# Redistribution of softmax normalization and transposed-attention copies among the Pool, vector and scalar engines

A Trainium2 kernel in raw Bass, reviewed for correctness before it was run.

## The reference

~~~python
import numpy as np
import jax
import jax.numpy as jnp
def _softmax(x, axis=-1):
    return jax.nn.softmax(x, axis=axis)
def _gelu(x):
    return jax.nn.gelu(x, approximate=True)
def _silu(x):
    return jax.nn.silu(x)
def _sigmoid(x):
    return jax.nn.sigmoid(x)
def _layernorm(x, axis=-1, eps=1e-05):
    m = jnp.mean(x, axis=axis, keepdims=True)
    v = jnp.var(x, axis=axis, keepdims=True)
    return (x - m) / jnp.sqrt(v + eps)
def _scatter_add(tgt, idx, src, axis=0):
    return tgt.at[idx].add(src)
def _segment_sum(src, seg, n):
    return jax.ops.segment_sum(src, seg, n)
kernel_name = 'mk_conv_seq_d1_conv_nchw256_r4_248427'
def setup_inputs(seed: int=0):
    np.random.seed(seed)
    _w = jnp.asarray
    def _rec_inputs():
        import jax
        import jax.numpy as jnp
        _gk = jax.random.key(seed)
        x = 7.22e-05 + 1 * jax.random.normal(jax.random.fold_in(_gk, 1), (8, 64, 16, 16), jnp.float32)
        return x
    x = _rec_inputs()
    def _L0_conv_setup():
        import jax, jax.numpy as jnp
        import numpy as np
        EPS = 1e-05
        GROUPS = 32
        def group_norm(x, w, b):
            B, C, H, W = x.shape
            g = GROUPS
            xr = x.reshape(B, g, C // g, H * W)
            mean = xr.mean(axis=(2, 3), keepdims=True)
            var = xr.var(axis=(2, 3), keepdims=True)
            h = ((xr - mean) / jnp.sqrt(var + EPS)).reshape(B, C, H, W)
            return h * w[None, :, None, None] + b[None, :, None, None]
        key = jax.random.key(seed)
        ks = jax.random.split(key, 7)
        B, C, H, W = (8, 64, 16, 16)
        d = C // 8
        x = jax.random.normal(ks[0], (B, C, H, W), dtype=jnp.float32)
        norm_w = 1.0 + 0.1 * jax.random.normal(ks[1], (C,), dtype=jnp.float32)
        norm_b = 0.1 * jax.random.normal(ks[2], (C,), dtype=jnp.float32)
        s = 1.0 / np.sqrt(C)
        Wq = jax.random.normal(ks[3], (d, C), dtype=jnp.float32) * s
        Wk = jax.random.normal(ks[4], (d, C), dtype=jnp.float32) * s
        Wv = jax.random.normal(ks[5], (C, C), dtype=jnp.float32) * s
        Wproj = jax.random.normal(ks[6], (C, C), dtype=jnp.float32) * s
        gamma = jnp.full((1,), 0.5, dtype=jnp.float32)
        return {'x': x, 'norm_w': norm_w, 'norm_b': norm_b, 'Wq': Wq, 'Wk': Wk, 'Wv': Wv, 'Wproj': Wproj, 'gamma': gamma}
    _L0_conv_all = _L0_conv_setup()
    _L0_conv_in = {k: v for k, v in _L0_conv_all.items() if k in ('norm_w', 'norm_b', 'Wq', 'Wk', 'Wv', 'Wproj', 'gamma')}
    del _L0_conv_all
    return {'x': x, 'L0_conv_norm_w': _L0_conv_in['norm_w'], 'L0_conv_norm_b': _L0_conv_in['norm_b'], 'L0_conv_Wq': _L0_conv_in['Wq'], 'L0_conv_Wk': _L0_conv_in['Wk'], 'L0_conv_Wv': _L0_conv_in['Wv'], 'L0_conv_Wproj': _L0_conv_in['Wproj'], 'L0_conv_gamma': _L0_conv_in['gamma']}
def reference(x, L0_conv_norm_w, L0_conv_norm_b, L0_conv_Wq, L0_conv_Wk, L0_conv_Wv, L0_conv_Wproj, L0_conv_gamma):
    import jax
    import jax.numpy as jnp
    def _L0_conv_ref(x, norm_w, norm_b, Wq, Wk, Wv, Wproj, gamma):
        import jax, jax.numpy as jnp
        import numpy as np
        EPS = 1e-05
        GROUPS = 32
        def group_norm(x, w, b):
            B, C, H, W = x.shape
            g = GROUPS
            xr = x.reshape(B, g, C // g, H * W)
            mean = xr.mean(axis=(2, 3), keepdims=True)
            var = xr.var(axis=(2, 3), keepdims=True)
            h = ((xr - mean) / jnp.sqrt(var + EPS)).reshape(B, C, H, W)
            return h * w[None, :, None, None] + b[None, :, None, None]
        B, C, H, W = x.shape
        N = H * W
        h = group_norm(x, norm_w, norm_b)
        hf = h.reshape(B, C, N)
        d = Wq.shape[0]
        q = jnp.einsum('dc,bcn->bnd', Wq, hf)
        k = jnp.einsum('dc,bcn->bdn', Wk, hf)
        v = jnp.einsum('oc,bcn->bno', Wv, hf)
        scale = d ** (-0.5)
        attn = jax.nn.softmax(jnp.einsum('bnd,bdm->bnm', q, k) * scale, axis=-1)
        out = jnp.einsum('bnm,bmo->bno', attn, v)
        out = out.transpose(0, 2, 1).reshape(B, C, H, W)
        proj = jnp.einsum('oc,bchw->bohw', Wproj, out)
        return x + gamma[0] * proj
    def _gn(v, G=32, eps=1e-05):
        B_, C_, H_, W_ = v.shape
        g = v.reshape(B_, G, C_ // G, H_, W_)
        m = jnp.mean(g, axis=(2, 3, 4), keepdims=True)
        s = jnp.var(g, axis=(2, 3, 4), keepdims=True)
        return ((g - m) / jnp.sqrt(s + eps)).reshape(v.shape)
    def _ln_c(v, eps=1e-06):
        m = jnp.mean(v, axis=1, keepdims=True)
        s = jnp.var(v, axis=1, keepdims=True)
        return (v - m) / jnp.sqrt(s + eps)
    def _ln_t(v, eps=1e-05):
        m = jnp.mean(v, axis=-1, keepdims=True)
        s = jnp.var(v, axis=-1, keepdims=True)
        return (v - m) / jnp.sqrt(s + eps)
    def _to_tokens(v):
        B_, C_, H_, W_ = v.shape
        return v.reshape(B_, C_, H_ * W_).transpose(0, 2, 1)
    def _from_tokens(t, like):
        B_, C_, H_, W_ = like.shape
        return t.transpose(0, 2, 1).reshape(B_, C_, H_, W_)
    x = _L0_conv_ref(x, L0_conv_norm_w, L0_conv_norm_b, L0_conv_Wq, L0_conv_Wk, L0_conv_Wv, L0_conv_Wproj, L0_conv_gamma)
    return x
_drawn_inputs = setup_inputs
def setup_inputs(seed=0):
    import zlib
    import numpy as np
    out = dict(_drawn_inputs(seed))
    spreads = {}
    factors = {'L0_conv_norm_w': 2.878}
    for name, (base, spread) in spreads.items():
        noise = np.random.default_rng([zlib.crc32(name.encode()), seed]).standard_normal(out[name].shape)
        drawn = base * np.exp(spread * noise) if base else spread * noise
        out[name] = jnp.asarray(drawn.astype(out[name].dtype))
    for name, factor in factors.items():
        out[name] = (out[name] * factor).astype(out[name].dtype)
    return out
~~~

## The kernel before

This version passed the check below.

~~~python
from contextlib import ExitStack
import concourse.bass as bass
from concourse import mybir
ALU = mybir.AluOpType
ACT = mybir.ActivationFunctionType
AX_X = mybir.AxisListType.X
F32 = mybir.dt.float32
F32R = mybir.dt.float32r
BF16 = mybir.dt.bfloat16
B, C, HH, WW = 8, 64, 16, 16
N = HH * WW
GROUPS = 32
CPG = C // GROUPS
D = C // 8
EPS = 1e-5
SCALE = float(D) ** -0.5
P = 128
PAIRS = B // 2
QUADS = B // 4
PARTS = 4
ROWS = PARTS * D
NH = N // P
NORM_W, NORM_B, GAMMA, QMASK, KMASK = range(5)
WQ = KMASK + 1
WK = WQ + 2 * ROWS
WV = WK + 2 * ROWS
WPROJ = WV + P
PACK_COLS = WPROJ + P
NORMED_BY_POOL = ()
COPIED_BY_DVE = (1,4)
WARM = (3968, 768, 896, 384)
def build_attention(nc, x, pack, out):
    x_pairs = x.rearrange("(j s) c n -> j (s c) n", s=2)
    out_pairs = out.rearrange("(j s) c n -> j (s c) n", s=2)
    with ExitStack() as ctx:
        def sb(name, shape, dt=F32):
            return ctx.enter_context(nc.sbuf_tensor(name, shape, dt))
        def bank(name):
            return ctx.enter_context(nc.psum_tensor(name, [P, 512], F32))
        def sem(name):
            return ctx.enter_context(nc.semaphore(name))
        X = sb("X", [P, PAIRS, N])
        par = sb("par", [P, PACK_COLS])
        zeros = sb("zeros", [P, 512], BF16)
        neg_half_g = sb("neg_half_g", [P, P])
        ident = sb("ident", [P, P])
        exponent = sb("exponent", [P, 2])
        warm_exp = sb("warm_exp", [P, 1])
        stats = sb("stats", [P, PAIRS, 6])
        mv = sb("mv", [P, PAIRS, 2])
        dev = sb("dev", [P, PAIRS])
        dev2 = sb("dev2", [P, PAIRS])
        var = sb("var", [P, PAIRS])
        neg_mean = sb("neg_mean", [P, PAIRS])
        rstd = sb("rstd", [P, PAIRS])
        mul = sb("mul", [P, PAIRS])
        XC = sb("XC", [P, PAIRS, N])
        H = sb("H", [P, PAIRS, N])
        WU = sb("WU", [P, P])
        QKhi = sb("QKhi", [P, QUADS, 2 * N], F32R)
        Qs = sb("Qs", [P, QUADS, N], F32R)
        Ks = sb("Ks", [P, QUADS, N], F32R)
        WQS = sb("WQS", [P, 2 * ROWS])
        U = sb("U", [P, PAIRS, NH, P])
        negmax = sb("negmax", [P, B, NH])
        den = sb("den", [P, B, NH])
        rec = sb("rec", [P, B, NH])
        E = sb("E", [P, B, NH, N])
        A = sb("A", [P, B, NH, N])
        AT = sb("AT", [P, B, NH, N])
        Y = sb("Y", [P, PAIRS, N])
        bank_t = [bank("t0"), bank("t1")]
        bank_q, bank_k = bank_t
        bank_s = [bank(f"s{i}") for i in range(4)]
        bank_u = bank("bank_u")
        bank_o = bank("bank_o")
        bank_gn = [bank_s[3], bank_s[2]]
        bank_m = bank_o
        last = PAIRS - 1
        outputs = [(p, slice(0, N), (bank_o, bank_u)[p % 2]) for p in range(last)]
        outputs += [(last, slice(0, P), bank_u), (last, slice(P, N), bank_o)]
        x_in = [sem(f"x_in{j}") for j in range(PAIRS)]
        par_in = sem("par_in")
        zeros_set, neg_g_set, ident_set = sem("zeros_set"), sem("neg_g_set"), sem("ident_set")
        exponent_set, wq_scaled, pool_chain = sem("exponent_set"), sem("wq_scaled"), sem("pool_chain")
        stats_done, mv_done, group_stats = sem("stats_done"), sem("mv_done"), sem("group_stats")
        dev_done, dev2_done, var_done, neg_mean_done = sem("dev_done"), sem("dev2_done"), sem("var_done"), sem("neg_mean_done")
        rstd_done, mul_done = sem("rstd_done"), sem("mul_done")
        center_even, center_odd = sem("center_even"), sem("center_odd")
        h_even, h_act = sem("h_even"), sem("h_act")
        wu_ready, wu_kept = sem("wu_ready"), sem("wu_kept")
        qk_ready, qk_high, qk_stacked = sem("qk_ready"), sem("qk_high"), sem("qk_stacked")
        u_ready, u_kept = sem("u_ready"), sem("u_kept")
        s_ready, max_done, exp_done = sem("s_ready"), sem("max_done"), sem("exp_done")
        rec_done, normed = sem("rec_done"), [sem("normed0"), sem("normed1")]
        turned, at_even, at_odd = sem("turned"), sem("at_even"), sem("at_odd")
        pv_ready = sem("pv_ready")
        y_done, y_out = sem("y_done"), sem("y_out")
        block = ctx.enter_context(nc.Block())
        @block.sync
        def _(sp):
            for j in (0, 2):
                sp.dma_start(X[:, j, :], x_pairs[j]).then_inc(x_in[j], 16)
            for j in range(last):
                sp.wait_ge(y_done, j + 1)
                sp.dma_start(out_pairs[j], Y[:, j, :]).then_inc(y_out, 16)
            for h in range(NH):
                tokens = slice(h * P, (h + 1) * P)
                sp.wait_ge(y_done, PAIRS + h)
                sp.dma_start(out_pairs[last][:, tokens], Y[:, last, tokens]).then_inc(y_out, 16)
            sp.wait_ge(y_out, 16 * (last + NH))
        @block.gpsimd
        def _(pool):
            nc.gpsimd.memset(ident[:], 0.0).then_inc(pool_chain, 1)
            nc.gpsimd.memset(neg_half_g[:], -1.0 / CPG).then_inc(pool_chain, 1)
            pool.wait_ge(pool_chain, 1)
            nc.gpsimd.affine_select(out=ident[:], in_=ident[:], compare_op=ALU.not_equal, fill=1.0, base=0,
                                    pattern=[[-1, P]], channel_multiplier=1).then_inc(ident_set, 1)
            blocks = neg_half_g[:].rearrange("p (g c) -> p g c", c=CPG)
            pool.wait_ge(pool_chain, 2)
            nc.gpsimd.affine_select(out=blocks, in_=blocks, compare_op=ALU.is_ge, fill=0.0, base=0,
                                    pattern=[[-CPG, P // CPG], [0, CPG]], channel_multiplier=1).then_inc(pool_chain, 1)
            pool.wait_ge(pool_chain, 3)
            nc.gpsimd.affine_select(out=blocks, in_=blocks, compare_op=ALU.is_ge, fill=0.0, base=CPG - 1,
                                    pattern=[[CPG, P // CPG], [0, CPG]], channel_multiplier=-1).then_inc(neg_g_set, 1)
            nc.gpsimd.memset(exponent[:], -0.5).then_inc(exponent_set, 1)
            pool.wait_ge(exponent_set, 1)
            for q in range(QUADS):
                two = slice(2 * q, 2 * q + 2)
                pool.wait_ge(var_done, q + 1)
                nc.gpsimd.tensor_tensor(rstd[:, two], var[:, two], exponent[:], ALU.pow).then_inc(rstd_done, 1)
                if q == 0:
                    pool.wait_ge(par_in, 16)
                    nc.gpsimd.tensor_scalar(WQS[:], par[:, WQ:WQ + 2 * ROWS], SCALE, None,
                                            ALU.mult).then_inc(wq_scaled, 1)
            pool.wait_ge(mul_done, 2)
            pool.wait_ge(center_even, 2)
            nc.gpsimd.tensor_scalar(H[:, 2, :], XC[:, 2, :], mul[:, 2:3], par[:, NORM_B:NORM_B + 1], ALU.mult,
                                    ALU.add).then_inc(h_even, 1)
            for b, h in NORMED_BY_POOL:
                pool.wait_ge(rec_done, b + 1)
                nc.gpsimd.tensor_scalar(A[:, b, h, :], E[:, b, h, :], rec[:, b, h:h + 1], None,
                                        ALU.mult).then_inc(normed[h], 1)
        @block.scalar
        def _(act):
            for j in (1, 3):
                act.dma_start(X[:, j, :], x_pairs[j]).then_inc(x_in[j], 16)
            act.dma_start(par[:], pack).then_inc(par_in, 16)
            act.wait_ge(zeros_set, 1)
            nc.scalar.activation(warm_exp[:], zeros[:, 0:1], ACT.Exp)
            def keep_high(q, t):
                act.wait_ge(qk_ready, 2 * q + t + 1)
                nc.scalar.copy(QKhi[:, q, t * N:(t + 1) * N], (bank_q, bank_k)[t][:, 0:N]).then_inc(qk_high, 1)
            def norm_odd(q):
                j = 2 * q + 1
                act.wait_ge(mul_done, q + 1)
                act.wait_ge(center_odd, q + 1)
                act.wait_ge(par_in, 16)
                nc.scalar.activation(H[:, j, :], XC[:, j, :], ACT.Identity, bias=par[:, NORM_B:NORM_B + 1],
                                     scale=mul[:, j:j + 1]).then_inc(h_act, 1)
            def center(q):
                j = 2 * q + 1
                act.wait_ge(x_in[j], 16)
                act.wait_ge(neg_mean_done, q + 1)
                nc.scalar.activation(XC[:, j, :], X[:, j, :], ACT.Identity,
                                     bias=neg_mean[:, j:j + 1]).then_inc(center_odd, 1)
            def keep_u(q):
                act.wait_ge(u_ready, q + 1)
                nc.scalar.copy(U[:, 2 * q:2 * q + 2, :, :].rearrange("p j h c -> p (j h c)"), bank_u[:]).then_inc(u_kept, 1)
            def exps(b):
                act.wait_ge(max_done, b + 1)
                for h in range(NH):
                    nc.scalar.activation(E[:, b, h, :], bank_s[b % 4][:, h * N:(h + 1) * N], ACT.Exp,
                                         bias=negmax[:, b, h:h + 1], accum_out=den[:, b, h:h + 1]).then_inc(exp_done, 1)
            def keep_turned(b):
                act.wait_ge(turned, b + 1)
                nc.scalar.copy(AT[:, b, :, :].rearrange("p m n -> p (m n)"),
                               bank_t[b % 2][:]).then_inc((at_even, at_odd)[b % 2], 1)
            def keep_wu():
                act.wait_ge(wu_ready, 1)
                nc.scalar.activation(WU[:], bank_m[:, 0:P], ACT.Copy,
                                     scale=par[:, GAMMA:GAMMA + 1]).then_inc(wu_kept, 1)
            center(0)
            keep_wu()
            norm_odd(0)
            center(1)
            keep_high(0, 0)
            keep_high(0, 1)
            norm_odd(1)
            keep_u(0)
            exps(0)
            exps(1)
            keep_u(1)
            for b in range(2, B):
                exps(b)
                if b - 2 not in COPIED_BY_DVE:
                    keep_turned(b - 2)
            keep_turned(B - 2)
        @block.vector
        def _(dve):
            nc.vector.memset(zeros[:], 0.0).then_inc(zeros_set, 1)
            def channel_stats(j):
                dve.wait_ge(x_in[j], 16)
                nc.vector.bn_stats(stats[:, j, :], X[:, j, :]).then_inc(stats_done, 1)
            def channel_mean_var(j):
                dve.wait_ge(stats_done, j + 1)
                nc.vector.bn_aggr(mv[:, j, :], stats[:, j, :]).then_inc(mv_done, 1)
            def of_quad(q):
                return slice(2 * q, 2 * q + 2), bank_gn[q][:, 0:4].rearrange("p (j t) -> p t j", t=2)
            def group_deviation(q):
                two, neg = of_quad(q)
                dve.wait_ge(group_stats, q + 1)
                nc.vector.tensor_tensor(dev[:, two], neg[:, 0, :], mv[:, two, 0], ALU.add).then_inc(dev_done, 1)
                nc.vector.tensor_copy(neg_mean[:, two], neg[:, 0, :]).then_inc(neg_mean_done, 1)
                dve.wait_ge(dev_done, q + 1)
                nc.vector.tensor_tensor(dev2[:, two], dev[:, two], dev[:, two], ALU.mult).then_inc(dev2_done, 1)
            def group_var(q):
                two, neg = of_quad(q)
                dve.wait_ge(dev2_done, q + 1)
                nc.vector.scalar_tensor_tensor(out=var[:, two], in0=dev2[:, two], scalar=EPS, in1=neg[:, 1, :],
                                               op0=ALU.add, op1=ALU.subtract).then_inc(var_done, 1)
            def center(q):
                j = 2 * q
                dve.wait_ge(neg_mean_done, q + 1)
                nc.vector.tensor_scalar(XC[:, j, :], X[:, j, :], neg_mean[:, j:j + 1], None,
                                        ALU.add).then_inc(center_even, 1)
            def factor(q):
                two = slice(2 * q, 2 * q + 2)
                if q == 0:
                    dve.wait_ge(par_in, 16)
                dve.wait_ge(rstd_done, q + 1)
                nc.vector.tensor_scalar(mul[:, two], rstd[:, two], par[:, NORM_W:NORM_W + 1], None,
                                        ALU.mult).then_inc(mul_done, 1)
            def norm_first():
                dve.wait_ge(center_even, 1)
                dve.wait_ge(mul_done, 1)
                nc.vector.tensor_scalar(H[:, 0, :], XC[:, 0, :], mul[:, 0:1], par[:, NORM_B:NORM_B + 1], ALU.mult,
                                        ALU.add).then_inc(h_even, 1)
            def keep_high(q, t):
                dve.wait_ge(qk_ready, 2 * q + t + 1)
                nc.vector.tensor_copy(QKhi[:, q, t * N:(t + 1) * N], (bank_q, bank_k)[t][:, 0:N]).then_inc(qk_high, 1)
            def stack(q, t):
                dst, src, mask = ((Qs, bank_q, QMASK), (Ks, bank_k, KMASK))[t]
                dve.wait_ge(qk_high, 2 * q + t + 1)
                nc.vector.scalar_tensor_tensor(out=dst[:, q, :], in0=QKhi[:, q, t * N:(t + 1) * N].bitcast(F32),
                                               scalar=par[:, mask:mask + 1], in1=src[:, 0:N],
                                               op0=ALU.mult, op1=ALU.add).then_inc(qk_stacked, 1)
            def row_max(b):
                dve.wait_ge(s_ready, b + 1)
                nc.vector.tensor_reduce(negmax[:, b, :], bank_s[b % 4][:].rearrange("p (h m) -> p h m", h=NH),
                                        AX_X, ALU.max, negate=True).then_inc(max_done, 1)
            def reciprocal(b):
                dve.wait_ge(exp_done, NH * (b + 1))
                nc.vector.reciprocal(rec[:, b, :], den[:, b, :]).then_inc(rec_done, 1)
            def normalize(b):
                dve.wait_ge(rec_done, b + 1)
                for h in range(NH):
                    if (b, h) not in NORMED_BY_POOL:
                        nc.vector.tensor_scalar(A[:, b, h, :], E[:, b, h, :], rec[:, b, h:h + 1], None,
                                                ALU.mult).then_inc(normed[h], 1)
            def keep_turned(b):
                dve.wait_ge(turned, b + 1)
                nc.vector.tensor_copy(AT[:, b, :, :].rearrange("p m n -> p (m n)"), bank_t[b % 2][:]).then_inc((at_even, at_odd)[b % 2], 1)
            def residual(n):
                p, tokens, bank = outputs[n]
                dve.wait_ge(pv_ready, n + 1)
                nc.vector.tensor_tensor(Y[:, p, tokens], bank[:, tokens], X[:, p, tokens],
                                        ALU.add).then_inc(y_done, 1)
            channel_stats(0)
            channel_stats(1)
            channel_mean_var(0)
            channel_mean_var(1)
            channel_stats(2)
            group_deviation(0)
            group_var(0)
            center(0)
            channel_stats(3)
            channel_mean_var(2)
            channel_mean_var(3)
            factor(0)
            norm_first()
            group_deviation(1)
            group_var(1)
            center(1)
            factor(1)
            stack(0, 0)
            stack(0, 1)
            row_max(0)
            row_max(1)
            keep_high(1, 0)
            keep_high(1, 1)
            stack(1, 0)
            stack(1, 1)
            for b in range(B):
                reciprocal(b)
                if b + 2 < B:
                    row_max(b + 2)
                normalize(b)
                if b - 1 in COPIED_BY_DVE:
                    keep_turned(b - 1)
                if b % 2 == 1 and b >= 5:
                    residual(b // 2 - 2)
            keep_turned(B - 1)
            residual(last - 1)
            for h in range(NH):
                residual(last + h)
        @block.tensor
        def _(pe):
            pe.wait_ge(zeros_set, 1)
            def keep_warm(stage, bank):
                left = WARM[stage]
                while left > 0:
                    n = min(left, 512)
                    nc.tensor.matmul(bank[:, 0:n], zeros[:, 0:P], zeros[:, 0:n], start=True, stop=True)
                    left -= n
            def weights_u():
                pe.wait_ge(par_in, 16)
                nc.tensor.matmul(bank_m[:, 0:P], par[:, WV:WV + P], par[:, WPROJ:WPROJ + P], start=True,
                                 stop=True).then_inc(wu_ready, 1)
            def group_stats_of(q):
                if q == 0:
                    pe.wait_ge(neg_g_set, 1)
                pe.wait_ge(mv_done, 2 * q + 2)
                nc.tensor.matmul(bank_gn[q][:, 0:4], neg_half_g[:],
                                 mv[:, 2 * q:2 * q + 2, :].rearrange("p j t -> p (j t)"), start=True,
                                 stop=True).then_inc(group_stats, 1)
            def project_qk(q):
                if q == 0:
                    pe.wait_ge(wq_scaled, 1)
                pe.wait_ge(h_even, q + 1)
                pe.wait_ge(h_act, q + 1)
                if q >= 1:
                    pe.wait_ge(qk_stacked, 2 * q)
                for dst, w in ((bank_q, WQS[:]), (bank_k, par[:, WK:WK + 2 * ROWS])):
                    for i, j in enumerate((2 * q, 2 * q + 1)):
                        mm = nc.tensor.matmul(dst[2 * ROWS * i:2 * ROWS * (i + 1), 0:N], w, H[:, j, :], start=True, stop=True)
                    mm.then_inc(qk_ready, 1)
            def project_u(q):
                if q == 0:
                    pe.wait_ge(wu_kept, 1)
                else:
                    pe.wait_ge(u_kept, q)
                for i, j in enumerate((2 * q, 2 * q + 1)):
                    for h in range(NH):
                        k = (i * NH + h) * P
                        mm = nc.tensor.matmul(bank_u[:, k:k + P], H[:, j, h * P:(h + 1) * P], WU[:], start=True,
                                              stop=True)
                mm.then_inc(u_ready, 1)
            def scores_by_query(p):
                if p % 2 == 0:
                    pe.wait_ge(qk_stacked, p + 2)
                for b in (2 * p, 2 * p + 1):
                    if p >= 2:
                        pe.wait_ge(exp_done, NH * (b - 3))
                    r = ROWS * (b % 4)
                    for h in range(NH):
                        mm = nc.tensor.matmul(bank_s[b % 4][:, h * N:(h + 1) * N],
                                              Qs[r:r + ROWS, b // 4, h * P:(h + 1) * P], Ks[r:r + ROWS, b // 4, :],
                                              start=True, stop=True)
                    mm.then_inc(s_ready, 1)
            def turn_attention(b):
                if b == 0:
                    pe.wait_ge(ident_set, 1)
                    pe.wait_ge(qk_stacked, 2 * QUADS)
                if b >= 2:
                    pe.wait_ge((at_even, at_odd)[b % 2], b // 2)
                for h in range(NH):
                    pe.wait_ge(normed[h], b + 1)
                    for m in range(NH):
                        mm = nc.tensor.transpose(bank_t[b % 2][:, m * N + h * P:m * N + (h + 1) * P],
                                                 A[:, b, h, m * P:(m + 1) * P], ident[:])
                mm.then_inc(turned, 1)
            def weigh_values(n):
                p, tokens, bank = outputs[n]
                pe.wait_ge(at_even, p + 1)
                pe.wait_ge(at_odd, p + 1)
                if p % 2 == 0:
                    pe.wait_ge(u_kept, p // 2 + 1)
                if n == 0:
                    pe.wait_ge(wu_kept, 1)
                if n == 1:
                    pe.wait_ge(u_kept, QUADS)
                if n >= 2:
                    pe.wait_ge(y_done, n - 1)
                for m in range(NH):
                    for i in range(2):
                        mm = nc.tensor.matmul(bank[i * C:(i + 1) * C, tokens], U[:, p, m, i * C:(i + 1) * C],
                                              AT[:, 2 * p + i, m, tokens], start=(m == 0), stop=(m == NH - 1))
                mm.then_inc(pv_ready, 1)
            keep_warm(0, bank_s[0])
            group_stats_of(0)
            keep_warm(1, bank_s[0])
            weights_u()
            keep_warm(2, bank_s[0])
            group_stats_of(1)
            keep_warm(3, bank_s[0])
            project_qk(0)
            project_u(0)
            scores_by_query(0)
            project_qk(1)
            project_u(1)
            scores_by_query(1)
            for p in range(PAIRS):
                if p + 2 < PAIRS:
                    scores_by_query(p + 2)
                turn_attention(2 * p)
                if p == last:
                    turn_attention(2 * p + 1)
                if p >= 1:
                    weigh_values(p - 1)
                if p < last:
                    turn_attention(2 * p + 1)
            for h in range(NH):
                weigh_values(last + h)
def pack_parameters(norm_w, norm_b, Wq, Wk, Wv, Wproj, gamma, np):
    pack = np.zeros((P, PACK_COLS), np.float32)
    part = (np.arange(P) % ROWS) // D
    pack[:, QMASK] = np.where(part >= 2, -1.0, 0.0)
    pack[:, KMASK] = np.where(part % 2 == 1, -1.0, 0.0)
    for s in range(2):
        rows = slice(s * C, (s + 1) * C)
        pack[rows, NORM_W], pack[rows, NORM_B] = norm_w, norm_b
        for part in range(PARTS):
            k = s * ROWS + part * D
            pack[rows, WQ + k:WQ + k + D] = Wq.T
            pack[rows, WK + k:WK + k + D] = Wk.T
        pack[rows, WV + s * C:WV + (s + 1) * C] = Wv
        pack[rows, WPROJ + s * C:WPROJ + (s + 1) * C] = Wproj.T
    pack[:, GAMMA] = gamma[0]
    return pack
def kernel(x, L0_conv_norm_w, L0_conv_norm_b, L0_conv_Wq, L0_conv_Wk, L0_conv_Wv, L0_conv_Wproj, L0_conv_gamma):
    import numpy as np
    import concourse.bacc as bacc
    from concourse.bass_utils import run_bass_kernel_spmd
    x = np.ascontiguousarray(x).reshape(B, C, N)
    pack = pack_parameters(*(np.asarray(v) for v in (L0_conv_norm_w, L0_conv_norm_b, L0_conv_Wq, L0_conv_Wk,
                                                      L0_conv_Wv, L0_conv_Wproj, L0_conv_gamma)), np)
    nc = bacc.Bacc("TRN2", target_bir_lowering=False, num_devices=1)
    arrays = {"x_dram": x, "pack_dram": pack}
    args = [nc.dram_tensor(name, v.shape, F32, kind="ExternalInput").ap() for name, v in arrays.items()]
    out = nc.dram_tensor("out_dram", (B, C, N), F32, kind="ExternalOutput").ap()
    build_attention(nc, *args, out)
    got = run_bass_kernel_spmd(nc, [arrays], core_ids=[0])
    return got.results[0]["out_dram"].reshape(B, C, HH, WW)
~~~

## The change

The change rebalances the steady-state attention loop. Three of the sixteen half-blocks of softmax normalization move from the vector engine to the otherwise idle Pool engine. The copies of the transposed attention for batches 1 and 4 move from the vector engine to the scalar engine. The vector engine then has less work per batch, and the arithmetic stays the same.

~~~diff
--- before.py
+++ after.py
@@ -25,10 +25,10 @@
 WK = WQ + 2 * ROWS
 WV = WK + 2 * ROWS
 WPROJ = WV + P
 PACK_COLS = WPROJ + P
-NORMED_BY_POOL = ()
-COPIED_BY_DVE = (1,4)
+NORMED_BY_POOL = ((1,1),(3,1),(5,1))
+COPIED_BY_DVE = ()
 WARM = (3968, 768, 896, 384)
 def build_attention(nc, x, pack, out):
     x_pairs = x.rearrange("(j s) c n -> j (s c) n", s=2)
     out_pairs = out.rearrange("(j s) c n -> j (s c) n", s=2)
~~~

## The check

The check is the build for the chip, then a run in the instruction-level simulator with its race detector on. The run must end, and the outputs must be finite and agree with the reference within bounds. The ways it can end:

A. it passes
B. a data race: two accesses to the same memory (SBUF, PSUM or DRAM) that nothing orders, a PSUM bank conflict among them
C. a semaphore race: a wait that different increments can meet, or an increment or clear that is not ordered with a wait and can change what the wait sees
D. deadlock or hang: instructions wait on each other for ever, whether the build finds the cycle, the simulator stops, or the run times out
E. NaN or inf turns up in an output or on the way
F. wrong values: finite, but they differ from the reference by more than the check allows
G. a read of memory that was never written or still holds another tile's data, or an access out of bounds
H. the build refuses the kernel: no space, an operand or instruction that the hardware rules do not allow, or a check of the builder such as low-precision accumulation
I. the chip stops the program with an error

## The review, before the run

The edit changes two tables. They decide who writes `A[:, b, 1, :]` for b = 1, 3, 5, who evacuates `bank_t` for b = 1 and 4, and who increments `normed[1]`, `at_even` and `at_odd`.

**`normed[1]`, the riskiest place.** Before the change, the vector engine made all eight increments in program order. PE's `pe.wait_ge(normed[h], b + 1)` therefore meant "batches 0..b are normalized". Now DVE increments for b = 0, 2, 4, 6, 7 and Pool for b = 1, 3, 5. The total is still eight, but the count has meaning only if the increments are ordered across the two engines.

- DVE(0,1) before Pool(1,1): ordered. Pool waits `rec_done >= 2`, and `reciprocal(1)` follows `normalize(0)` on DVE.
- Pool(1,1) before DVE(2,1): this needs an edge from Pool to DVE ahead of `normalize(2)`. After `reciprocal(1)`, DVE runs `row_max(3)` (`s_ready >= 4`), `normalize(1)` for h = 0 only, `reciprocal(2)` (`exp_done >= 6`), `row_max(4)` (`s_ready >= 5`) and `normalize(2)`.
  - `exps(2)` on ACT needs only `max_done >= 3` and comes before `keep_turned(0)`.
  - PE issues `scores_by_query(2)`, which supplies `s_ready` 5, before `turn_attention(0)`, and it waits only on `qk_stacked` and `exp_done`.
  - None of these depends on Pool(1,1).

So `normed[1]` can reach 2 as DVE(0,1) + DVE(2,1) while Pool is still writing `A[:, 1, 1, :]`. `turn_attention(1)` waits for exactly 2, and two different sets of increments can meet that wait.

The same gap repeats twice. DVE(4,1) needs `exps(4)`, which follows `keep_turned(1)`, and `row_max(6)`, which follows only `turn_attention(1)`; neither waits for Pool(3,1). DVE(6,1) needs `exps(6)`, which follows `keep_turned(3)`; it does not wait for Pool(5,1).

Likely timing hides this. Pool has one 256-element pass, while DVE has two 512-element PSUM reductions and several other operations first. Simulated values are probably right, but the order rests on time alone. The same missing edge leaves PE's read of `A[:, 1, 1, :]` unordered with Pool's write, so a detector could name that as a data race instead. The semaphore fault is the more direct description.

**Other shared semaphores.** `h_even` is incremented by DVE then Pool, but Pool waits `center_even >= 2`, which follows `norm_first` on DVE. `qk_high` passes from ACT to DVE through `qk_stacked` and `qk_ready`. `at_even` is now wholly ACT. `at_odd` is ACT for 1, 3, 5 and DVE for 7; `turn_attention(7)` waits `at_odd >= 3` before `turned` reaches 8, so that handoff is ordered. The author closed every other cross-engine count, but not `normed[1]`.

**Pool's inputs.** `rec_done >= b + 1` covers `rec`. It also covers `E` transitively, because `reciprocal(b)` waits `exp_done >= 2(b+1)`. `E`, `A` and `rec` have a separate slot per batch, so nothing is overwritten.

**Deadlock.** ACT now runs `keep_turned(1)` after `exps(3)` and `keep_turned(4)` after `exps(6)`'s successor in the loop, `exps(6)` itself being the trip for b = 6. `turn_attention(1)` needs `normed` at 2, which does not depend on later ACT work. `exps(4)` through `exps(7)` each wait on turns whose scores and `at_*` counts are already available. `residual(0)` and `residual(1)` get `pv_ready` after `at_odd` 1 and 2. The chain ends.

**PSUM.** `bank_t` alternates, and `turn_attention(b)` waits for the copy of b - 2. `bank_s`, `bank_u` and `bank_o` are untouched.

**Build and numerics.** Pool already runs a `tensor_scalar` with a per-partition pointer scalar on `H[:, 2, :]`. The new operands are fp32 in SBUF, which satisfies the Trainium skill's "PSUM" page: GpSimd has no path to PSUM. The multiply is the same one as before.

The least trusted place is `.then_inc(normed[h], 1)` in the Pool loop, set against the same increment in DVE's `normalize`.

A 13%, B 13%, C 69%, D 1%, E 1%, F 1%, G 1%, H 1%, I 0%.

Forecast: C

## The result

The version failed with a semaphore race.

~~~text
SemaphoreRace: PE (I-360) waits for semaphore $136 normed1 >= 2, which can be met by Pool (I-89) (incremented it to 2) and also by DVE (I-243) (incremented it to 3): on hardware the wait may pass after either.
~~~

## The repair

A later version passed the same check. Against the failing version:

~~~diff
--- before.py
+++ after.py
@@ -27,6 +27,7 @@
 WPROJ = WV + P
 PACK_COLS = WPROJ + P
 NORMED_BY_POOL = ((1,1),(3,1),(5,1))
+NORMED_BY_DVE = [(b, h) for b in range(B) for h in range(NH) if (b, h) not in NORMED_BY_POOL]
 COPIED_BY_DVE = ()
 WARM = (3968, 768, 896, 384)
 def build_attention(nc, x, pack, out):
@@ -92,7 +93,7 @@
         qk_ready, qk_high, qk_stacked = sem("qk_ready"), sem("qk_high"), sem("qk_stacked")
         u_ready, u_kept = sem("u_ready"), sem("u_kept")
         s_ready, max_done, exp_done = sem("s_ready"), sem("max_done"), sem("exp_done")
-        rec_done, normed = sem("rec_done"), [sem("normed0"), sem("normed1")]
+        rec_done, normed_dve, normed_pool = sem("rec_done"), sem("normed_dve"), sem("normed_pool")
         turned, at_even, at_odd = sem("turned"), sem("at_even"), sem("at_odd")
         pv_ready = sem("pv_ready")
         y_done, y_out = sem("y_done"), sem("y_out")
@@ -140,7 +141,7 @@
             for b, h in NORMED_BY_POOL:
                 pool.wait_ge(rec_done, b + 1)
                 nc.gpsimd.tensor_scalar(A[:, b, h, :], E[:, b, h, :], rec[:, b, h:h + 1], None,
-                                        ALU.mult).then_inc(normed[h], 1)
+                                        ALU.mult).then_inc(normed_pool, 1)
         @block.scalar
         def _(act):
             for j in (1, 3):
@@ -257,7 +258,7 @@
                 for h in range(NH):
                     if (b, h) not in NORMED_BY_POOL:
                         nc.vector.tensor_scalar(A[:, b, h, :], E[:, b, h, :], rec[:, b, h:h + 1], None,
-                                                ALU.mult).then_inc(normed[h], 1)
+                                                ALU.mult).then_inc(normed_dve, 1)
             def keep_turned(b):
                 dve.wait_ge(turned, b + 1)
                 nc.vector.tensor_copy(AT[:, b, :, :].rearrange("p m n -> p (m n)"), bank_t[b % 2][:]).then_inc((at_even, at_odd)[b % 2], 1)
@@ -365,7 +366,10 @@
                 if b >= 2:
                     pe.wait_ge((at_even, at_odd)[b % 2], b // 2)
                 for h in range(NH):
-                    pe.wait_ge(normed[h], b + 1)
+                    if (b, h) in NORMED_BY_POOL:
+                        pe.wait_ge(normed_pool, NORMED_BY_POOL.index((b, h)) + 1)
+                    else:
+                        pe.wait_ge(normed_dve, NORMED_BY_DVE.index((b, h)) + 1)
                     for m in range(NH):
                         mm = nc.tensor.transpose(bank_t[b % 2][:, m * N + h * P:m * N + (h + 1) * P],
                                                  A[:, b, h, m * P:(m + 1) * P], ident[:])
~~~

## Which parts matter

Each of these was run through the same check:

- only the part of the repair at lines 30 to 30 (from `COPIED_BY_DVE = ()`) of the failing version: failed with a semaphore race, as before

## Why

**The fault.** `NORMED_BY_POOL = ((1,1),(3,1),(5,1))` gives the semaphore `normed[1]` two incrementing engines. DVE's `normalize` still ends in `.then_inc(normed[h], 1)`, now for h = 1 only at b = 0, 2, 4, 6 and 7. Pool's loop ends in the same increment for b = 1, 3 and 5. PE still reads the count as a batch number, with `pe.wait_ge(normed[h], b + 1)`.

That reading held while DVE made all eight increments in program order. With two engines, it holds only if each Pool increment is ordered before DVE's next one.

**How the message arises.** The wait `normed1 >= 2` belongs to `turn_attention(1)` at h = 1.

1. DVE(0,1) raises the count to 1. It precedes Pool(1,1), because Pool waits `rec_done` >= 2 and `reciprocal(1)` follows `normalize(0)` on DVE.
2. Pool(1,1) raised it to 2 in this run.
3. DVE(2,1) raised it to 3 in this run.

Between `reciprocal(1)` and DVE(2,1), DVE runs `row_max(3)`, the h = 0 half of `normalize(1)`, `reciprocal(2)`, `row_max(4)` and the h = 0 half of `normalize(2)`. Their waits are on `s_ready`, `rec_done` and `exp_done`. None of these leads back to Pool(1,1): PE issues the scores for batch 4 ahead of `turn_attention(0)`, and `exps(2)` comes before any turned copy on ACT.

So DVE(2,1) may also be the increment that brings the count to 2. PE would then pass while Pool has not finished `A[:, 1, 1, :]`. By the code, the waits for 4 and 6 have the same gap against DVE(4,1) and DVE(6,1). The tool names only the wait for 2.

**The repair.** `normed_dve` and `normed_pool` have one incrementing engine each. PE now picks the semaphore by who wrote the half-block and waits for that half-block's position in its engine's order.

- The DVE list has 13 entries, with b outer and h inner, as in `normalize`. For example, (0,1) is 2, (2,1) is 5 and (7,1) is 13.
- The Pool list gives 1, 2 and 3.

A satisfied wait therefore proves that the named write is complete. This cures the missing order between Pool's write and PE's read, and does not merely quiet the check.

The working lines are the new semaphores, the two changed increments and the two branches of the PE wait; they belong together. The list `NORMED_BY_DVE` alone was run and failed as before, since nothing uses it there. The branch needs it for its counts.

Merging DVE's two halves into one semaphore does not look essential. Keeping `normed` for DVE, with recounted waits, and adding only a Pool semaphore should also serve; not run.

`COPIED_BY_DVE = ()` touches no increment of `normed[1]` and remains in the passing version, so nothing points to it as the cause.

**Not settled.** The failing run shows Pool first, so it does not show wrong values. How often DVE would overtake Pool is not shown.

## On a chip

It can do harm: if DVE's second `normed[1]` increment lands before Pool's first, PE can transpose `A[:, 1, 1, :]` before Pool has finished writing it, and batch 1 can come out wrong with nothing to signal it. This rests on the code and on the Trainium skill's "The Big Picture" page, by which engines run in parallel and are ordered only by semaphores. The skill's "SBUF" page adds that a DVE instruction in a 2-port mode can block a Pool instruction for its whole length, so Pool may fall behind, but no chip run is shown.

## The review in hindsight

The review was right, and the deciding step was testing the handoff in both directions. It closed "DVE(0,1) before Pool(1,1)" with `rec_done >= 2`, then asked for an edge from Pool to DVE ahead of `normalize(2)`. It traced the `exp_done` and `s_ready` waits on that path to ACT and PE work that does not depend on Pool(1,1). Its conclusion, that `normed[1]` can reach 2 as DVE(0,1) + DVE(2,1), is the second way of meeting the wait that the tool reports, with DVE(2,1) in the place of Pool(1,1).

Its comparison with `h_even`, `qk_high` and `at_odd` was also useful. Those counts pass between engines too, but each has an ordering wait, so sharing alone was not taken as the fault. The passing version keeps the `at_odd` handoff.

The deadlock paragraph is muddled where it places `keep_turned(4)` relative to `exps(6)`: the trip for b = 6 simply runs `exps(6)` and then `keep_turned(4)`. Its conclusion is unaffected.

## What to carry to other kernels

When some trips of a loop move to another engine, list every semaphore that the moved instruction increments, and ask whether a waiter still reads its count as a trip number. For each pair of consecutive increments by different engines, find the wait that orders them, in both directions of the handoff. If one direction has none, one cure is to give each compute engine its own semaphore and to wait, for each item read, for its position in that engine's own order, as the passing version does.
